# A change to a kernel

A Trainium2 kernel in Tile for eight cores. Each change is traced through the code before it is run; then its result is given, and at the end why.

## The inputs

From the reference program:

~~~python
kernel_name = 'mk_seq_postln_d1_jaxref_r4_035990'
~~~

The reference program's inputs, by name, type and shape, before any split over the cores:

~~~text
L0_attn_x: bfloat16 [16, 512, 256]
L0_attn_Wr: bfloat16 [256, 256]
L0_attn_Wk: bfloat16 [256, 256]
L0_attn_Wv: bfloat16 [256, 256]
L0_attn_Wo: bfloat16 [256, 256]
L0_attn_W1: bfloat16 [1024, 256]
L0_attn_b1: bfloat16 [1024]
L0_attn_W2: bfloat16 [256, 1024]
L0_attn_b2: bfloat16 [256]
L0_attn_ln1_g: bfloat16 [256]
L0_attn_ln1_b: bfloat16 [256]
L0_attn_ln2_g: bfloat16 [256]
L0_attn_ln2_b: bfloat16 [256]
L0_ffn_We: bfloat16 [8, 256, 256]
L0_ffn_be: bfloat16 [8, 256]
L0_ffn_Wg: bfloat16 [256, 8]
L0_ffn_bg: bfloat16 [8]
~~~

## The kernel

This version passes the check below.

~~~python
from concourse import bass, mybir
from concourse.masks import make_identity
from concourse.replica_groups import get_cc_xor_peer_info
F32 = mybir.dt.float32
BF16 = mybir.dt.bfloat16
F16 = mybir.dt.float16
U32 = mybir.dt.uint32
I32 = mybir.dt.int32
ALU = mybir.AluOpType
ACTF = mybir.ActivationFunctionType
PSUM = bass.MemoryType.PSUM
T = 512
D = 256
F = 1024
E = 8
RW = 27
HW = 36
OW = 20
SYNC = 2.0**-10
XS = 1.0 / 64
PAD = 64
EPS = 1e-5
DECAY = 0.9
def input_shard_spec():
    return {"L0_attn_x": (("core_a", "core_b", "hbm"), None, None)}
def kernel(tc, ins, outs):
    nc = tc.nc
    out = outs[0]
    x = ins["L0_attn_x"]
    def g(n):
        return ins["L0_attn_" + n]
    from contextlib import ExitStack
    with ExitStack() as es:
        cp = es.enter_context(tc.tile_pool(name="const", bufs=1))
        st = [es.enter_context(tc.tile_pool(name=f"s{s}", bufs=1)) for s in range(2)]
        pp = [es.enter_context(tc.tile_pool(name=f"ps{s}", bufs=4, space=PSUM)) for s in range(2)]
        def ps(s, shape=(128, 512), dt=F32):
            return pp[s].tile(list(shape), dt, tag="ps", name="ps")
        nc.scalar.preload_act_table_set("natural_log_exp_and_others")
        pid = nc.sync.partition_id()
        xtok = [st[s].tile([128, 4, D], BF16, name="xtok") for s in range(2)]
        nat = {n: cp.tile([128, 2, D], BF16, name="n" + n) for n in ("Wr", "Wk", "Wv", "Wo")}
        def ld_x(eng, s):
            eng.dma_start(out=xtok[s][:], in_=x[s].rearrange("(b p) d -> p b d", p=128))
        def ld_w(eng, n):
            eng.dma_start(out=nat[n][:], in_=g(n)[:, :].rearrange("(m p) d -> p m d", p=128))
        ld_x(nc.sync, 0)
        ld_w(nc.scalar, "Wr")
        ld_w(nc.gpsimd, "Wk")
        ld_w(nc.sync, "Wv")
        ld_x(nc.scalar, 1)
        ld_w(nc.sync, "Wo")
        xpb = [st[s].tile([128, 4, D], BF16, name="xpb") for s in range(2)]
        nW1 = cp.tile([128, 8, D], BF16, name="nW1")
        nc.sync.dma_start(out=nW1[:], in_=g("W1")[:, :].rearrange("(m p) d -> p m d", p=128))
        nW2 = cp.tile([128, 2, F], BF16, name="nW2")
        nc.sync.dma_start(out=nW2[:], in_=g("W2")[:, :].rearrange("(m p) f -> p m f", p=128))
        We = cp.tile([128, 2, E, D], BF16, name="We")
        for k in range(2):
            nc.sync.dma_start(out=We[:, k], in_=ins["L0_ffn_We"][:, k * 128 : (k + 1) * 128, :].rearrange("e p o -> p e o"))
        Wg = cp.tile([128, 2, E], BF16, name="Wg")
        nc.sync.dma_start(out=Wg[:], in_=ins["L0_ffn_Wg"][:, :].rearrange("(k p) e -> p k e", p=128))
        be = cp.tile([8, D], BF16, name="be")
        nc.sync.dma_start(out=be[:], in_=ins["L0_ffn_be"][:, :])
        bg = cp.tile([1, E], BF16, name="bg")
        nc.sync.dma_start(out=bg[:], in_=ins["L0_ffn_bg"][:].unsqueeze(0))
        def colvec(src, n, name, scale=1.0):
            b = cp.tile([128, n], BF16, name=name + "b")
            nc.sync.dma_start(out=b[:], in_=src[:].rearrange("(k p) -> p k", p=128))
            f = cp.tile([128, n], F32, name=name)
            nc.gpsimd.tensor_scalar(out=f[:], in0=b[:], scalar1=scale, scalar2=0.0, op0=ALU.mult, op1=ALU.add)
            return f
        g1c = colvec(g("ln1_g"), 2, "g1c", XS)
        b1c = colvec(g("ln1_b"), 2, "b1c", XS)
        fb1 = colvec(g("b1"), 8, "fb1")
        fb2 = colvec(g("b2"), 2, "fb2")
        g2r = cp.tile([128, D], BF16, name="g2r")
        nc.sync.dma_start(out=g2r[:], in_=g("ln2_g")[:].partition_broadcast(128))
        b2r = cp.tile([128, D], BF16, name="b2r")
        nc.sync.dma_start(out=b2r[:], in_=g("ln2_b")[:].partition_broadcast(128))
        for s in range(2):
            nc.sync.dma_start(out=xpb[s][:], in_=x[s].rearrange("(p b) d -> p b d", b=4))
        idb = cp.tile([128, 128], BF16, name="idb")
        make_identity(nc, idb[:])
        idf = cp.tile([128, 128], F32, name="idf")
        nc.gpsimd.tensor_copy(out=idf[:], in_=idb[:])
        ones1 = cp.tile([1, 128], BF16, name="ones1")
        nc.gpsimd.memset(ones1[:], 1.0)
        decay = cp.tile([128, T], F32, name="decay")
        nc.gpsimd.memset(decay[:], DECAY)
        EX = cp.tile([128, 128], BF16, name="EX")
        nc.gpsimd.tensor_scalar(out=EX[:], in0=idb[:], scalar1=1.0 / XS, scalar2=0.0, op0=ALU.mult, op1=ALU.add)
        epsc = cp.tile([128, 1], F32, name="epsc")
        nc.gpsimd.memset(epsc[:], EPS)
        oneb = cp.tile([128, 1], BF16, name="oneb")
        nc.gpsimd.memset(oneb[:], 1.0)
        iota = cp.tile([128, E], F32, name="iota")
        for e in range(E):
            nc.gpsimd.memset(iota[:, e : e + 1], float(e))
        sel = cp.tile([8, E, 128], BF16, name="sel")
        nc.gpsimd.tensor_copy(out=sel[:], in_=idb[0:8, 0:8].unsqueeze(2).to_broadcast([8, 8, 128]))
        def views(s):
            v = {}
            def raw(name, nbytes):
                return st[s].tile([128, nbytes // 4], F32, name=name)
            bigA, bigB, c8 = raw("bigA", 18432), raw("bigB", 16384), raw("c8", 8192)
            tokA, x3t, xt = raw("tokA", 4096), raw("x3t", 4608), raw("xt", 2048)
            v["X1"] = bigA[:, 0 : 6 * 18 * 32].rearrange("p (m c l) -> p m c l", m=6, l=32)
            v["X2"] = bigA[:].rearrange("p (m c l) -> p m c l", m=8, l=32)
            v["xs"] = bigA[:, 0:4096].bitcast(BF16).rearrange("p (k e t) -> p k e t", k=2, e=E)
            v["W1"] = bigB[:, 0 : 6 * T].rearrange("p (m c l) -> p m c l", m=6, l=32)
            v["W2"] = bigB[:].rearrange("p (m c l) -> p m c l", m=8, l=32)
            v["Gb"] = bigB[:, 0:2048].bitcast(BF16).rearrange("p (e t) -> p e t", e=E)
            v["every"] = [c8[:].bitcast(BF16).rearrange("p (r f) -> p r f", r=8), bigB[:, 2048:4096].bitcast(BF16).rearrange("p (r f) -> p r f", r=8)]
            v["hk"] = c8[:, 0 : 2 * T].rearrange("p (k t) -> p k t", k=2)
            v["s1"] = c8[:].bitcast(BF16).rearrange("p (f t) -> p f t", f=8)
            v["x1n"] = v["t3"] = tokA[:].rearrange("p (b d) -> p b d", b=4)
            v["X3"] = x3t[:].rearrange("p (m c l) -> p m c l", m=2, l=16)
            v["x3"] = x3t[:, 0:1024].rearrange("p (b d) -> p b d", b=4)
            v["xT"] = v["xh"] = xt[:].bitcast(BF16).rearrange("p (k t) -> p k t", k=2)
            v["xl"] = st[s].tile([128, 2, T], BF16, name="xl")[:]
            v["mine"] = st[s].tile([128, 4, D], BF16, name="mine")[:]
            v["W3"] = st[s].tile([128, 2, T // 16, 16], F32, name="W3")[:]
            v["y"] = st[s].tile([128, 2, T], F16, name="y")[:]
            v["sk"] = st[s].tile([128, T], BF16, name="sk")[:]
            v["x1h"] = st[s].tile([128, 2, T], F16, name="x1h")[:]
            v["s2"] = st[s].tile([128, 2, T], BF16, name="s2")[:]
            v["xb"] = st[s].tile([128, 4, D], F32, name="xb")[:]
            small = {}
            def sm(name, shape, dt=F32):
                if name not in small:
                    small[name] = st[s].tile(list(shape), dt, name=name)
                return small[name]
            v["sm"] = sm
            return v
        V = [views(s) for s in range(2)]
        dms = cp.tile([128, 6], F32, name="dms")
        WT = {}
        def evac(i, out, in_):
            if i % 2 == 0:
                nc.vector.tensor_copy(out=out, in_=in_)
            else:
                nc.scalar.copy(out=out, in_=in_)
        def tr_x(s):
            p = ps(s, (128, 2, T), BF16)
            for k in range(2):
                for b in range(4):
                    nc.tensor.transpose(p[:, k, b * 128 : (b + 1) * 128], xtok[s][:, b, k * 128 : (k + 1) * 128], idb[:])
            for k in range(2):
                evac(k, V[s]["xT"][:, k], p[:, k])
        def tr_w(n, s, i, dt=BF16):
            t = cp.tile([128, 2, D], dt, name="T" + n)
            p = ps(s, (128, 2, D), BF16)
            for k in range(2):
                for m in range(2):
                    nc.tensor.transpose(p[:, k, m * 128 : (m + 1) * 128], nat[n][:, m, k * 128 : (k + 1) * 128], idb[:])
            evac(i, t[:], p[:])
            WT[n] = t
        def lif(s, ph, X, Wt, m, L, W, serial, post):
            C = T // L
            sm = V[s]["sm"]
            v, wt, v0 = (sm(n + ph, [128, m, C]) for n in ("v", "wt", "v0"))
            def drive(q):
                return X[:, :, q // L : q // L + C, q % L]
            def reset(out, w):
                nc.vector.scalar_tensor_tensor(out=out, in0=w, scalar=2.0, in1=w, op0=ALU.is_lt, op1=ALU.mult)
            def charge(out, v, x):
                nc.vector.scalar_tensor_tensor(out=out, in0=v, scalar=0.5, in1=x, op0=ALU.mult, op1=ALU.add)
            if serial:
                for t in range(T):
                    w = Wt[:, :, t // L, t % L]
                    xt = X[:, :, (PAD + t) // L, t % L]
                    if t == 0:
                        nc.vector.tensor_copy(out=w, in_=xt)
                    else:
                        reset(v[:, :, 0], Wt[:, :, (t - 1) // L, (t - 1) % L])
                        charge(w, v[:, :, 0], xt)
                post()
                return
            for j in range(1, W + L):
                wp = drive(PAD - W) if j == 1 else (wt[:] if j <= W else Wt[:, :, :, j - 1 - W])
                vv = v0 if j == W else v
                reset(vv[:], wp)
                charge(wt[:] if j < W else Wt[:, :, :, j - W], vv[:], drive(PAD - W + j))
            post()
            ve = sm("ve" + ph, [128, m, C + 1])
            nc.gpsimd.memset(ve[:, :, 0:1], 0.0)
            reset(ve[:, :, 1:], Wt[:, :, :, L - 1])
            nc.vector.tensor_tensor(out=v[:], in0=v0[:], in1=ve[:, :, 0:C], op=ALU.subtract)
            d = s * 3 + int(ph) - 1
            nc.vector.tensor_reduce(out=dms[:, d : d + 1], in_=v[:], op=ALU.max, axis=mybir.AxisListType.XY, apply_absolute_value=True)
        def rstd_of(s, mv, tag, want_nm=True):
            n = mv.shape[1]
            sm = V[s]["sm"]
            r = sm("r" + tag, [128, n])
            ln = sm("ln" + tag, [128, n])
            nc.scalar.activation(out=ln[:], in_=mv[:, :, 1], func=ACTF.Ln, bias=epsc[:], scale=1.0)
            nc.scalar.activation(out=r[:], in_=ln[:], func=ACTF.Exp, scale=-0.5)
            if not want_nm:
                return r, None
            nm = sm("nm" + tag, [128, n])
            nc.vector.scalar_tensor_tensor(out=nm[:], in0=mv[:, :, 0], scalar=-1.0, in1=r[:], op0=ALU.mult, op1=ALU.mult)
            return r, nm
        def stats(s, zs, tag):
            bs = V[s]["sm"]("bs" + tag, [128, 4, 6])
            mv = V[s]["sm"]("mv" + tag, [128, 4, 2])
            for b in range(4):
                nc.vector.bn_stats(out=bs[:, b], in_=zs[b])
                nc.vector.bn_aggr(out=mv[:, b], in_=bs[:, b])
            return mv
        def normalize(b, out, z, mv, r, nm):
            if b % 2:
                nc.scalar.activation(out=out, in_=z, func=ACTF.Identity, scale=r[:, b : b + 1], bias=nm[:, b : b + 1])
            else:
                nc.vector.tensor_scalar(out=out, in0=z, scalar1=mv[:, b, 0:1], scalar2=r[:, b : b + 1], op0=ALU.subtract, op1=ALU.mult)
        def zbanks(s):
            banks = [ps(s), ps(s)]
            return banks, [banks[b // 2][:, (b % 2) * D : (b % 2 + 1) * D] for b in range(4)]
        def add_T(zs, t, ident, first, last, step=1):
            for b in range(4):
                for k in range(2):
                    nc.tensor.matmul(
                        zs[b][:, k * 128 : (k + 1) * 128], lhsT=t[:, k, b * 128 : (b + 1) * 128] if step == 1 else t[:, k, b::4], rhs=ident[:],
                        start=(first and b % 2 == 0 and k == 0), stop=(last and b % 2 == 1 and k == 1), skip_group_check=True,
                    )
        def drive_evac(i, X, f, L, p, scale, bias):
            o = X[:, f, PAD // L :, :]
            pi = p[:].rearrange("p (c l) -> p c l", l=L)
            if i % 2:
                nc.scalar.activation(out=o, in_=pi, func=ACTF.Identity, bias=bias, scale=scale)
            else:
                nc.vector.tensor_scalar(out=o, in0=pi, scalar1=scale, scalar2=bias, op0=ALU.mult, op1=ALU.add)
        def drive1(s):
            X = V[s]["X1"]
            nc.gpsimd.memset(X[:, :, 0 : PAD // 32, :], 0.0)
            for i, n in enumerate(("Wr", "Wk", "Wv")):
                for m in range(2):
                    p = ps(s)
                    for k in range(2):
                        nc.tensor.matmul(p[:], lhsT=WT[n][:, k, m * 128 : (m + 1) * 128], rhs=V[s]["xT"][:, k, :], start=(k == 0), stop=(k == 1))
                    evac(m, X[:, i * 2 + m, 2:, :], p[:].rearrange("p (c l) -> p c l", l=32))
        def body(s, serial):
            v = V[s]
            y, x1h = v["y"], v["x1h"]
            def post1():
                fl = lambda m: v["W1"][:, m].rearrange("p c l -> p (c l)")
                kv, h = v["hk"][:, 0], v["hk"][:, 1]
                for k in range(2):
                    nc.vector.tensor_scalar(out=v["sk"], in0=fl(2 + k), scalar1=2.0, scalar2=None, op0=ALU.is_ge)
                    nc.vector.scalar_tensor_tensor(out=kv, in0=fl(4 + k), scalar=2.0, in1=v["sk"], op0=ALU.is_ge, op1=ALU.mult)
                    nc.vector.tensor_tensor_scan(out=h, data0=decay[:], data1=kv, initial=0.0, op0=ALU.mult, op1=ALU.add)
                    nc.vector.scalar_tensor_tensor(out=y[:, k], in0=fl(k), scalar=2.0, in1=h, op0=ALU.is_ge, op1=ALU.mult)
            lif(s, "1", v["X1"], v["W1"], 6, 32, RW, serial, post1)
            yield
            banks, zs = zbanks(s)
            add_T(zs, v["xT"], idb, True, False)
            for b in range(4):
                for k in range(2):
                    nc.tensor.matmul(zs[b], lhsT=y[:, k, b * 128 : (b + 1) * 128], rhs=WT["Wo"][:, k, :], start=False, stop=(k == 1 and b % 2 == 1), skip_group_check=True)
            mv = stats(s, zs, "1")
            r, nm = rstd_of(s, mv, "1")
            x1n = v["x1n"]
            for b in range(4):
                normalize(b, x1n[:, b], zs[b], mv, r, nm)
            for k in range(2):
                p = ps(s)
                for b in range(4):
                    nc.tensor.transpose(p[:, b * 128 : (b + 1) * 128], x1n[:, b, k * 128 : (k + 1) * 128], idf[:])
                if k:
                    nc.scalar.activation(out=x1h[:, k], in_=p[:], func=ACTF.Identity, scale=g1c[:, k : k + 1], bias=b1c[:, k : k + 1])
                else:
                    nc.vector.tensor_scalar(out=x1h[:, k], in0=p[:], scalar1=g1c[:, k : k + 1], scalar2=b1c[:, k : k + 1], op0=ALU.mult, op1=ALU.add)
            X = v["X2"]
            nc.gpsimd.memset(X[:, :, 0 : PAD // 32, :], 0.0)
            for f in range(8):
                p = ps(s)
                for k in range(2):
                    nc.tensor.matmul(p[:], lhsT=W1T[:, k, f * 128 : (f + 1) * 128], rhs=x1h[:, k, :], start=(k == 0), stop=(k == 1))
                drive_evac(f, X, f, 32, p, 1.0 / XS, fb1[:, f : f + 1])
            def post2():
                for f in range(8):
                    nc.vector.tensor_scalar(out=v["s1"][:, f], in0=v["W2"][:, f].rearrange("p c l -> p (c l)"), scalar1=2.0, scalar2=None, op0=ALU.is_ge)
            lif(s, "2", X, v["W2"], 8, 32, HW, serial, post2)
            yield
            X = v["X3"]
            nc.gpsimd.memset(X[:, :, 0 : PAD // 16, :], 0.0)
            for m in range(2):
                p = ps(s)
                for f in range(8):
                    nc.tensor.matmul(p[:], lhsT=W2T[:, f, m * 128 : (m + 1) * 128], rhs=v["s1"][:, f, :], start=(f == 0), stop=(f == 7))
                drive_evac(m, X, m, 16, p, 1.0, fb2[:, m : m + 1])
            def post3():
                for m in range(2):
                    nc.vector.tensor_scalar(out=v["s2"][:, m], in0=v["W3"][:, m].rearrange("p c l -> p (c l)"), scalar1=2.0, scalar2=None, op0=ALU.is_ge)
            lif(s, "3", X, v["W3"], 2, 16, OW, serial, post3)
        def lockstep(gens):
            gens = list(gens)
            while gens:
                gens = [t for t in gens if next(t, "end") != "end"]
        tr_x(0)
        tr_w("Wr", 0, 0)
        tr_w("Wk", 1, 1)
        tr_w("Wv", 0, 0)
        drive1(0)
        tr_x(1)
        drive1(1)
        tr_w("Wo", 0, 1)
        W1T = cp.tile([128, 2, F], BF16, name="W1T")
        for k in range(2):
            p = ps(1, (128, F), BF16)
            for m in range(8):
                nc.tensor.transpose(p[:, m * 128 : (m + 1) * 128], nW1[:, m, k * 128 : (k + 1) * 128], idb[:])
            nc.scalar.copy(out=W1T[:, k, :], in_=p[:])
        W2T = cp.tile([128, 8, D], BF16, name="W2T")
        for h in range(2):
            p = ps(1, (128, 4, D), BF16)
            for f in range(4):
                for m in range(2):
                    ff = h * 4 + f
                    nc.tensor.transpose(p[:, f, m * 128 : (m + 1) * 128], nW2[:, m, ff * 128 : (ff + 1) * 128], idb[:])
            nc.scalar.copy(out=W2T[:, h * 4 : (h + 1) * 4, :], in_=p[:])
        for s in range(2):
            for b in range(4):
                nc.gpsimd.tensor_tensor(out=V[s]["xb"][:, b], in0=xpb[s][:, b], in1=b2r[:], op=ALU.add)
        def tail(s):
            sm = V[s]["sm"]
            t3, x3, xh, xl = (V[s][n] for n in ("t3", "x3", "xh", "xl"))
            banks, zs = zbanks(s)
            add_T(zs, V[s]["x1h"], EX, True, False, 4)
            add_T(zs, V[s]["s2"], idb, False, True, 4)
            mv = stats(s, zs, "2")
            r, nm = rstd_of(s, mv, "2", False)
            yield
            for b in range(4):
                nc.vector.scalar_tensor_tensor(out=t3[:, b], in0=zs[b], scalar=mv[:, b, 0:1], in1=g2r[:], op0=ALU.subtract, op1=ALU.mult)
            for b in range(4):
                nc.vector.scalar_tensor_tensor(out=t3[:, b], in0=t3[:, b], scalar=r[:, b : b + 1], in1=V[s]["xb"][:, b], op0=ALU.mult, op1=ALU.add)
            mv = stats(s, [t3[:, b] for b in range(4)], "3")
            r, nm = rstd_of(s, mv, "3")
            yield
            for b in range(4):
                normalize(b, x3[:, b], t3[:, b], mv, r, nm)
            yield
            for k in range(2):
                p = ps(s)
                for b in range(4):
                    nc.tensor.transpose(p[:, b * 128 : (b + 1) * 128], x3[:, b, k * 128 : (k + 1) * 128], idf[:])
                nc.scalar.copy(out=xh[:, k], in_=p[:])
                nc.vector.tensor_tensor(out=xl[:, k], in0=p[:], in1=xh[:, k], op=ALU.subtract)
            yield
            lp = ps(s, (128, 4, E))
            for b in range(4):
                tok = slice(b * 128, (b + 1) * 128)
                for i, xx in enumerate((xh, xl)):
                    for k in range(2):
                        nc.tensor.matmul(lp[:, b], lhsT=xx[:, k, tok], rhs=Wg[:, k, :], start=(i == 0 and k == 0), stop=False)
                nc.tensor.matmul(lp[:, b], lhsT=ones1[:], rhs=bg[:], start=False, stop=True)
            lg = sm("lg", [128, 4, E])
            nc.vector.tensor_copy(out=lg[:], in_=lp[:])
            mx, ix = sm("mx", [128, 4, 8]), sm("ix", [128, 4, 8], U32)
            for b in range(4):
                nc.vector.max(out=mx[:, b], in_=lg[:, b])
            dd, ee = sm("dd", [128, 4]), sm("ee", [128, 4])
            nc.vector.tensor_tensor(out=dd[:], in0=mx[:, :, 1], in1=mx[:, :, 0], op=ALU.subtract)
            nc.scalar.activation(out=ee[:], in_=dd[:], func=ACTF.Exp)
            for b in range(4):
                nc.vector.max_index(out=ix[:, b], in_max=mx[:, b], in_values=lg[:, b])
            yield
            ixf = sm("ixf", [128, 4, 2])
            nc.vector.tensor_copy(out=ixf[:], in_=ix[:, :, 0:2])
            G = sm("G", [128, 2, 4, E])
            for i in range(2):
                nc.vector.tensor_tensor(out=G[:, i], in0=iota[:].unsqueeze(1).to_broadcast([128, 4, E]), in1=ixf[:, :, i : i + 1].to_broadcast([128, 4, E]), op=ALU.is_equal)
            gt, den = sm("gt", [128, 4, 2]), sm("den", [128, 4])
            nc.vector.tensor_scalar(out=den[:], in0=ee[:], scalar1=1.0, scalar2=None, op0=ALU.add)
            nc.vector.reciprocal(out=gt[:, :, 0], in_=den[:])
            nc.vector.tensor_tensor(out=gt[:, :, 1], in0=gt[:, :, 0], in1=ee[:], op=ALU.mult)
            for i in range(2):
                nc.vector.tensor_tensor(out=G[:, i], in0=G[:, i], in1=gt[:, :, i : i + 1].to_broadcast([128, 4, E]), op=ALU.mult)
            nc.vector.tensor_tensor(out=G[:, 0], in0=G[:, 0], in1=G[:, 1], op=ALU.add)
            p = ps(s, (8, 512))
            for b in range(4):
                nc.tensor.transpose(p[:, b * 128 : (b + 1) * 128], G[:, 0, b, :], idf[:])
            GT = sm("GT", [8, T], BF16)
            nc.scalar.copy(out=GT[:], in_=p[:])
            yield
            Gb, xs = V[s]["Gb"], V[s]["xs"]
            for e in range(E):
                p = ps(s)
                nc.tensor.matmul(p[:], lhsT=sel[:, e, :], rhs=GT[:], start=True, stop=True)
                nc.scalar.copy(out=Gb[:, e, :], in_=p[:])
                for k in range(2):
                    eng = nc.gpsimd if (k == 1 and e % 3 == 2) else nc.vector
                    eng.tensor_tensor(out=xs[:, k, e, :], in0=xh[:, k, :], in1=Gb[:, e, :], op=ALU.mult)
            yield
            if "z4" not in V[s]:
                V[s]["z4"] = zbanks(s)
            zs = V[s]["z4"][1]
            add_T(zs, xh, idb, True, False)
            add_T(zs, xl, idb, False, False)
            for b in range(4):
                tok = slice(b * 128, (b + 1) * 128)
                nc.tensor.matmul(zs[b], lhsT=GT[:, tok], rhs=be[:], start=False, stop=False, skip_group_check=True)
                for e in range(E):
                    for k in range(2):
                        nc.tensor.matmul(zs[b], lhsT=xs[:, k, e, tok], rhs=We[:, k, e, :], start=False, stop=(e == 7 and k == 1 and b % 2 == 1), skip_group_check=True)
        def norm4(s, h):
            sm = V[s]["sm"]
            zs, mine = V[s]["z4"][1], V[s]["mine"]
            bs, mv = sm(f"bs4{h}", [128, 2, 6]), sm(f"mv4{h}", [128, 2, 2])
            for i in range(2):
                nc.vector.bn_stats(out=bs[:, i], in_=zs[2 * h + i])
                nc.vector.bn_aggr(out=mv[:, i], in_=bs[:, i])
            r, nm = rstd_of(s, mv, f"4{h}")
            for i in range(2):
                normalize(i, mine[:, 2 * h + i], zs[2 * h + i], mv, r, nm)
        def whole(s, serial):
            yield from body(s, serial)
            yield
            yield from tail(s)
            if s == 0:
                yield
                for h in range(2):
                    norm4(s, h)
        run = [whole(s, False) for s in range(2)]
        for _ in range(3):
            for t in run:
                next(t)
        bad = cp.tile([128, 6], BF16, name="bad")
        nc.vector.tensor_scalar(out=bad[:], in0=dms[:], scalar1=SYNC, scalar2=None, op0=ALU.is_gt)
        p = ps(0, (1, 6))
        nc.tensor.matmul(p[0:1, :], lhsT=oneb[:], rhs=bad[:], start=True, stop=True)
        flag = cp.tile([1, 1], I32, name="flag")
        nc.vector.tensor_reduce(out=flag[:], in_=p[0:1, :], op=ALU.max, axis=mybir.AxisListType.X)
        flag = nc.values_load(flag[0:1, 0:1], engines=[mybir.EngineType.PE, mybir.EngineType.DVE, mybir.EngineType.Activation, mybir.EngineType.Pool])
        lockstep(run)
        with tc.If(flag != 0):
            for s in range(2):
                tr_x(s)
                drive1(s)
            lockstep(whole(s, True) for s in range(2))
        pieces = [(s, h) for s in range(2) for h in range(2)]
        for h in range(2):
            norm4(1, h)
        def part(s, h):
            return V[s]["mine"][:, 2 * h : 2 * h + 2].rearrange("p b d -> p (b d)")
        ev = [V[s]["every"][h] for s, h in pieces]
        with tc.collective(replica_groups=[list(range(8))], shared_outs=ev, sems=4) as cc:
            for arm in tc.SwitchCoreId([mybir.EngineType.Pool], n=128):
                me = arm.logical % 8
                if me:
                    root = get_cc_xor_peer_info(arm.logical, me)
                    for i, (s, h) in enumerate(pieces):
                        cc.remote_dma(ev[i][:, me, :], part(s, h), remote_sem=cc.sems[i], pid=root.peer_pid, routing_id=root.peer_routing_id, dma_engine_mask=root.peer_dma_mask)
                else:
                    cc.wait_entry_barrier(synchronizes=ev)
                    for i in range(4):
                        n = sum(get_cc_xor_peer_info(arm.logical ^ c, c).peer_dma_mask.bit_count() for c in range(1, 8))
                        cc.wait_inc(cc.sems[i], n, acquire=[ev[i]])
        o = out[:, :, :].rearrange("(r s) (p b) d -> s p r (b d)", s=2, p=128)
        with tc.If(pid == 0):
            for i, (s, h) in enumerate(pieces):
                cols = slice(h * 2 * D, (h + 1) * 2 * D)
                nc.sync.dma_start(out=o[s][:, 0, cols], in_=part(s, h))
                nc.sync.dma_start(out=o[s][:, 1:8, cols], in_=ev[i][:, 1:8, :])
~~~

## The check

Each version is built for the chip and then run in the instruction-level simulator with its race detector on. The run must end, and the outputs must be finite and agree with the reference within bounds. A version can fail by a data race, a semaphore race, a deadlock, NaN or inf, wrong values, a read of memory that it has not written, or a refusal by the build. The simulator fills memory that was never written with NaN and refuses most reads of bytes that still belong to an earlier tile. Tile gives a tile its slot at its first write; tiles of one tag take their slots in the order in which the code first writes them, while other ready work may be reordered; a deadlock over slots is found when the kernel is built.

## Change 1, to the kernel above

~~~diff
--- before.py
+++ after.py
@@ -33,26 +33,30 @@
     with ExitStack() as es:
         cp = es.enter_context(tc.tile_pool(name="const", bufs=1))
         st = [es.enter_context(tc.tile_pool(name=f"s{s}", bufs=1)) for s in range(2)]
-        pp = [es.enter_context(tc.tile_pool(name=f"ps{s}", bufs=4, space=PSUM)) for s in range(2)]
+        pp = [es.enter_context(tc.tile_pool(name="ps", bufs=7, space=PSUM))] * 2
+        pj = es.enter_context(tc.tile_pool(name="psj", bufs=1, space=PSUM))
         def ps(s, shape=(128, 512), dt=F32):
             return pp[s].tile(list(shape), dt, tag="ps", name="ps")
         nc.scalar.preload_act_table_set("natural_log_exp_and_others")
         pid = nc.sync.partition_id()
         xtok = [st[s].tile([128, 4, D], BF16, name="xtok") for s in range(2)]
-        nat = {n: cp.tile([128, 2, D], BF16, name="n" + n) for n in ("Wr", "Wk", "Wv", "Wo")}
+        every = [cp.tile([128, 8, 2 * D], BF16, name=f"every{i}") for i in range(4)]
+        wide = every[0][:].rearrange("p r f -> p (r f)")
+        nat = {n: wide[:, i * 512 : (i + 1) * 512].rearrange("p (m d) -> p m d", m=2) for i, n in enumerate(("Wr", "Wk", "Wv", "Wo"))}
         def ld_x(eng, s):
             eng.dma_start(out=xtok[s][:], in_=x[s].rearrange("(b p) d -> p b d", p=128))
         def ld_w(eng, n):
-            eng.dma_start(out=nat[n][:], in_=g(n)[:, :].rearrange("(m p) d -> p m d", p=128))
+            eng.dma_start(out=nat[n], in_=g(n)[:, :].rearrange("(m p) d -> p m d", p=128))
         ld_x(nc.sync, 0)
         ld_w(nc.scalar, "Wr")
         ld_w(nc.gpsimd, "Wk")
         ld_w(nc.sync, "Wv")
         ld_x(nc.scalar, 1)
         ld_w(nc.sync, "Wo")
-        xpb = [st[s].tile([128, 4, D], BF16, name="xpb") for s in range(2)]
-        nW1 = cp.tile([128, 8, D], BF16, name="nW1")
-        nc.sync.dma_start(out=nW1[:], in_=g("W1")[:, :].rearrange("(m p) d -> p m d", p=128))
+        c8 = [st[s].tile([128, 2048], F32, name="c8") for s in range(2)]
+        xpb = [c8[s][:, 0:512].bitcast(BF16).rearrange("p (b d) -> p b d", b=4) for s in range(2)]
+        nW1 = wide[:, 2048:4096].rearrange("p (m d) -> p m d", m=8)
+        nc.sync.dma_start(out=nW1, in_=g("W1")[:, :].rearrange("(m p) d -> p m d", p=128))
         nW2 = cp.tile([128, 2, F], BF16, name="nW2")
         nc.sync.dma_start(out=nW2[:], in_=g("W2")[:, :].rearrange("(m p) f -> p m f", p=128))
         We = cp.tile([128, 2, E, D], BF16, name="We")
@@ -79,7 +83,7 @@
         b2r = cp.tile([128, D], BF16, name="b2r")
         nc.sync.dma_start(out=b2r[:], in_=g("ln2_b")[:].partition_broadcast(128))
         for s in range(2):
-            nc.sync.dma_start(out=xpb[s][:], in_=x[s].rearrange("(p b) d -> p b d", b=4))
+            nc.sync.dma_start(out=xpb[s], in_=x[s].rearrange("(p b) d -> p b d", b=4))
         idb = cp.tile([128, 128], BF16, name="idb")
         make_identity(nc, idb[:])
         idf = cp.tile([128, 128], F32, name="idf")
@@ -90,6 +94,8 @@
         nc.gpsimd.memset(decay[:], DECAY)
         EX = cp.tile([128, 128], BF16, name="EX")
         nc.gpsimd.tensor_scalar(out=EX[:], in0=idb[:], scalar1=1.0 / XS, scalar2=0.0, op0=ALU.mult, op1=ALU.add)
+        warm = cp.tile([128, T], BF16, name="warm")
+        nc.gpsimd.memset(warm[:], 0.0)
         epsc = cp.tile([128, 1], F32, name="epsc")
         nc.gpsimd.memset(epsc[:], EPS)
         oneb = cp.tile([128, 1], BF16, name="oneb")
@@ -103,25 +109,24 @@
             v = {}
             def raw(name, nbytes):
                 return st[s].tile([128, nbytes // 4], F32, name=name)
-            bigA, bigB, c8 = raw("bigA", 18432), raw("bigB", 16384), raw("c8", 8192)
-            tokA, x3t, xt = raw("tokA", 4096), raw("x3t", 4608), raw("xt", 2048)
+            bigA, bigB = raw("bigA", 18432), raw("bigB", 16384)
+            tokA, xt, yt = raw("tokA", 4096), raw("xt", 2048), raw("yt", 2048)
             v["X1"] = bigA[:, 0 : 6 * 18 * 32].rearrange("p (m c l) -> p m c l", m=6, l=32)
             v["X2"] = bigA[:].rearrange("p (m c l) -> p m c l", m=8, l=32)
+            v["X3"] = bigA[:, 0:1152].rearrange("p (m c l) -> p m c l", m=2, l=16)
+            v["x3"] = bigA[:, 2048:3072].rearrange("p (b d) -> p b d", b=4)
             v["xs"] = bigA[:, 0:4096].bitcast(BF16).rearrange("p (k e t) -> p k e t", k=2, e=E)
             v["W1"] = bigB[:, 0 : 6 * T].rearrange("p (m c l) -> p m c l", m=6, l=32)
             v["W2"] = bigB[:].rearrange("p (m c l) -> p m c l", m=8, l=32)
-            v["Gb"] = bigB[:, 0:2048].bitcast(BF16).rearrange("p (e t) -> p e t", e=E)
-            v["every"] = [c8[:].bitcast(BF16).rearrange("p (r f) -> p r f", r=8), bigB[:, 2048:4096].bitcast(BF16).rearrange("p (r f) -> p r f", r=8)]
-            v["hk"] = c8[:, 0 : 2 * T].rearrange("p (k t) -> p k t", k=2)
-            v["s1"] = c8[:].bitcast(BF16).rearrange("p (f t) -> p f t", f=8)
+            v["W3"] = bigB[:, 0:1024].rearrange("p (m c l) -> p m c l", m=2, l=16)
+            v["Gb"] = bigB[:, 2048:4096].bitcast(BF16).rearrange("p (e t) -> p e t", e=E)
+            v["hk"] = c8[s][:, 0 : 2 * T].rearrange("p (k t) -> p k t", k=2)
+            v["s1"] = c8[s][:].bitcast(BF16).rearrange("p (f t) -> p f t", f=8)
             v["x1n"] = v["t3"] = tokA[:].rearrange("p (b d) -> p b d", b=4)
-            v["X3"] = x3t[:].rearrange("p (m c l) -> p m c l", m=2, l=16)
-            v["x3"] = x3t[:, 0:1024].rearrange("p (b d) -> p b d", b=4)
             v["xT"] = v["xh"] = xt[:].bitcast(BF16).rearrange("p (k t) -> p k t", k=2)
-            v["xl"] = st[s].tile([128, 2, T], BF16, name="xl")[:]
+            v["y"] = yt[:].bitcast(F16).rearrange("p (k t) -> p k t", k=2)
+            v["xl"] = yt[:].bitcast(BF16).rearrange("p (k t) -> p k t", k=2)
             v["mine"] = st[s].tile([128, 4, D], BF16, name="mine")[:]
-            v["W3"] = st[s].tile([128, 2, T // 16, 16], F32, name="W3")[:]
-            v["y"] = st[s].tile([128, 2, T], F16, name="y")[:]
             v["sk"] = st[s].tile([128, T], BF16, name="sk")[:]
             v["x1h"] = st[s].tile([128, 2, T], F16, name="x1h")[:]
             v["s2"] = st[s].tile([128, 2, T], BF16, name="s2")[:]
@@ -422,6 +427,11 @@
                 yield
                 for h in range(2):
                     norm4(s, h)
+        anchors = []
+        def anchor(src, n):
+            a = cp.tile([128, 1], BF16, name=f"anchor{len(anchors)}")
+            nc.gpsimd.tensor_copy(out=a[:], in_=src)
+            anchors.append((a, n))
         run = [whole(s, False) for s in range(2)]
         for _ in range(3):
             for t in run:
@@ -433,7 +443,33 @@
         flag = cp.tile([1, 1], I32, name="flag")
         nc.vector.tensor_reduce(out=flag[:], in_=p[0:1, :], op=ALU.max, axis=mybir.AxisListType.X)
         flag = nc.values_load(flag[0:1, 0:1], engines=[mybir.EngineType.PE, mybir.EngineType.DVE, mybir.EngineType.Activation, mybir.EngineType.Pool])
+        sm = [V[s]["sm"] for s in range(2)]
+        anchor(V[0]["W3"][:, 0, 0, 12:13], 2)
+        for t in run:
+            next(t)
+        anchor(sm[0]("mv2", [128, 4, 2])[:, 3, 0:1], 8)
+        for t in run:
+            next(t)
+            s = run.index(t)
+            anchor(V[s]["t3"][:, 0, 0:1], 6)
+            anchor(V[s]["t3"][:, 3, 0:1], 8)
+        for t in run:
+            next(t)
+        for t in run:
+            next(t)
+            s = run.index(t)
+            anchor(V[s]["xl"][:, 1, 0:1], 6)
+        for t in run:
+            next(t)
+            s = run.index(t)
+            anchor(sm[s]("mx", [128, 4, 8])[:, 3, 0:1], 8)
+        for t in run:
+            next(t)
         lockstep(run)
+        junk = pj.tile([1, 512], F32, name="junk")
+        for a, n in anchors:
+            for _ in range(n):
+                nc.tensor.matmul(junk[:], lhsT=a[:], rhs=warm[:], start=True, stop=True)
         with tc.If(flag != 0):
             for s in range(2):
                 tr_x(s)
@@ -444,7 +480,7 @@
             norm4(1, h)
         def part(s, h):
             return V[s]["mine"][:, 2 * h : 2 * h + 2].rearrange("p b d -> p (b d)")
-        ev = [V[s]["every"][h] for s, h in pieces]
+        ev = [t[:] for t in every]
         with tc.collective(replica_groups=[list(range(8))], shared_outs=ev, sems=4) as cc:
             for arm in tc.SwitchCoreId([mybir.EngineType.Pool], n=128):
                 me = arm.logical % 8
~~~

### Trace

1. The diff, hunk by hunk.
 - PSUM: two pools of 4 banks become one pool of 7 (tag "ps", both streams) plus `psj` with 1.
 - `every` becomes four [128, 8, 512] BF16 tiles. `nat` and `nW1` become views of `every[0]`, and `xpb` becomes a view of `c8`.
 - `warm` is added, [128, 512] BF16.
 - `views`: X3 and x3 move into bigA, W3 into bigB, and Gb moves to the upper half of bigB. y and xl share `yt`.
 - `anchor` is added: a Pool copy of one column.
 - The second half of the run is stepped by hand with anchors. Then come `junk` matmuls.
 - `ev` becomes the four new tiles.

2. PSUM total: 7 + 1 = 8 banks. `junk` is [1, 512] F32, which is 2 KiB, one bank. It fits exactly.

3. Can the shared seven slots deadlock? The long-lived tiles are the `z4` pairs. `V[0]["z4"]` and `V[1]["z4"]` are first written before the `tc.If`. The If rewrites them (`if "z4" not in V[s]` is false there), and `norm4(1, h)` reads z4 of stream 1 after it. So 4 slots are held through the If and 3 are left.
 - Body chunk two inside the If: `zbanks` takes 2 and each transpose `p` takes 1, so 3 suffice. The two banks are freed by the normalize calls, which need no later "ps" tile.
 - First tail chunk: stream 0 takes 2, stream 1's first bank takes the third, and stream 1's second bank finds none free. Code order places stream 0's t3 reads after that point.

4. Do stream 0's banks free without stream 1's second bank? Their last readers are `in0=zs[b]` in the first t3 loop, which needs `mv` of stream 0 and `g2r` and writes tokA. tokA's old readers are transposes into earlier, already written tiles. None depends on stream 1. First writes within the tag keep code order, but the ready DVE reads may go ahead of the blocked matmul. Slot 0 comes free and the fourth tile gets it. There is no cycle, only a stall.

5. Before the If: tail chunk one needs 4 of 7. Later p tiles are short-lived, then z4 takes 2 + 2. The `p` for `bad` is read once by the reduce. With four z4 banks held, norm4(0) needs no new bank. No shortage arises.

6. Accumulation bits: each `add_T(..., True, ...)` sets start on the first matmul of each bank (`b % 2 == 0 and k == 0`), and a bank still holds one tile. Sharing the pool mixes no two open groups in a bank. `junk` uses start=True on its own bank.

7. Views by numbers. `wide` has 4096 elements: nat 0..2047 (4 × 512), nW1 2048..4095 (8 × 256). The DMA loads write all of it before the transposes read it. `tr_w` and the W1T transposes lie outside the If, so nothing needs these weights again.
 - `xpb`: 512 fp32 words are 1024 BF16 = 4 × 256. Its reads, the Pool adds into `xb`, stand in the code before `run` starts, and `hk`/`s1` write c8 only inside the run and the later fallback. That WAR lies on one tile, `c8[s]`, so Tile tracks it. The fallback uses `xb`, not `xpb`.

8. bigA: X3 is 2·36·16 = 1152 words, and 36·16 = 576 = PAD + T. Does the X3 memset hit live X2? lif 2's reads of X2 come earlier in code and on the same tile, so it waits. x3 at 2048..3071 is written after lif 3. `xs` covers 0..4095 but is written after x3's transposes. bigA holds 4608 words.

9. bigB: W3 is 0..1023, written in lif 3. W2's last readers are post2 and the `reset(ve...)` of lif 2, both earlier. Gb at words 2048..4095 is 8·512 BF16 and is clear of W3. The anchor on `W3[:, 0, 0, 12:13]` reads column 12, written at j = 20 + 12 = 32, and j runs to 35. It is written before the read.

10. yt: y is F16, 2·512, read by the Wo matmuls in body chunk two. xl is written four tail chunks later and read up to z4. In the fallback, y is rewritten after the outer reads of xl. Tracked on one tile.

11. Stepping: three earlier rounds leave `whole` at the yield after `body`. Next 4 is stats "2", so `mv2` exists for its anchor. Next 5 is t3, 6 is x3, 7 is xh/xl, 8 is lg and mx, 9 is GT. The `mv2` and `mx` lookups return existing tiles with real writers. Generator 1 still has Gb and z4 left, so no bare `next` meets its end. `lockstep(run)` finishes both.

12. Anchors: sources are SBUF views of [128, 1], legal on Pool, which cannot reach PSUM. There are 1 + 1 + 4 + 2 + 2 = 10 with distinct names, all finite. The junk matmul has lhsT [128, 1], rhs [128, 512], both BF16, and output [1, 512]. `warm` is zeroed by a memset. A Pool copy waiting on DVE adds a stall; its producers precede it in code, so no loop forms.

13. Space per partition, tiles rounded to 32 B.
 - Const: 40192 − 8192 (nat, nW1) + 32768 + 1024 + 320 = 66112.
 - Each stream's large tiles: 77312 − 2048 (xpb) − 4608 (x3t) − 2048 (xl) − 4096 (W3) − 2048 (y) + 2048 (yt) = 64512. Small: 4704 (lif) + 384 + 192 (stats) + 448 (rstd) + 1824 (gate) = 7552. Sum 72064, twice is 144128.
 - Total 210240. The Trainium skill's SBUF page gives about 208 KiB usable, leaving about 2,600 bytes. The net growth over the passing version is only the 320 bytes of anchors.

14. Collective: are `every[1..3]` read unwritten? Root reads `ev[i][:, 1:8, :]`, the rows that the seven peers send. Row 0 is never read. `wait_inc(..., acquire=[ev[i]])` precedes the stores. Could a peer overwrite `every[0]` while root still transposes nat? The tile is in `shared_outs` and `synchronizes=ev`, and those transposes lie far earlier on the same tile. How the collective treats a tile with no local write before it is not in the printed lines. Its declaration as an out and the remote writes are the only printed accesses, and every core runs the same allocation.

15. Weighing: no fault was followed to a failure. The riskiest new access is stream 1's second tail bank inside the If with three free slots. `in0=zs[b]` of stream 0, ready without it, closes that. Next are the fresh `every` tiles and the margin of about 2,600 bytes. The forecast is that the run ends with matching outputs.

Verdict before the run: it passes the check (chance of passing: 79 in 100).

### Result

The version passed the check.

## Why change 1 passed

A near version deadlocked:

~~~text
concourse.bass_interp.DeadlockException: Deadlock detected!
Tile ps_5182 (needed by I-5187, InstMatmult from kernel.py::227) is waiting for a slot of tag 'ps' (without tag= or offset=, a tile's tag is its name) of pool 'ps1' (bufs=3); all of that tag's slots are held by ps_1756, ps_1757, ps_5181.
If the tiles on a line above must be live at the same time, raise bufs= for their tag or give some of them another tag.
Core 0, ins I-5188, InstMatmult from kernel.py::227 deadlocked waiting for instruction I-5187, InstMatmult from kernel.py::227 to start in instruction I-5188
[cut]
~~~

From that version to this one:

~~~diff
--- before.py
+++ after.py
@@ -34,5 +34,5 @@
         cp = es.enter_context(tc.tile_pool(name="const", bufs=1))
         st = [es.enter_context(tc.tile_pool(name=f"s{s}", bufs=1)) for s in range(2)]
-        pp = [es.enter_context(tc.tile_pool(name=f"ps{s}", bufs=4 - s, space=PSUM)) for s in range(2)]
+        pp = [es.enter_context(tc.tile_pool(name="ps", bufs=7, space=PSUM))] * 2
         pj = es.enter_context(tc.tile_pool(name="psj", bufs=1, space=PSUM))
         def ps(s, shape=(128, 512), dt=F32):
~~~

The easiest place to break is the fallback under `tc.If(flag != 0)`. Both `z4` pairs are written before it. `if "z4" not in V[s]` keeps the same tiles in use there, and `norm4(1, h)` reads stream 1's pair after the If. Four PSUM slots are therefore taken, and every `zbanks(s)` needs two more.

The line that keeps it right is `pp = [...(name="ps", bufs=7, space=PSUM)] * 2`: 7 − 4 leaves three slots that either stream may use. A body pair plus one transpose tile fits. In the tail, stream 0 takes two and stream 1's first bank takes the third. Stream 0's t3 reads depend on nothing of stream 1, so they can run and free a slot.

The near version had `bufs=4 - s`, so stream 1 had three slots of its own. Its message lists `ps_1756`, `ps_1757` and `ps_5181` as holders while `ps_5182` waits in pool `ps1`. The first two are likely `V[1]["z4"]`, the other two a fallback `zbanks(1)` pair, likely the body's. `add_T` writes both banks, and in the body the first cannot be freed early: `normalize` reads it only after `rstd_of` has the statistics of all four blocks, so of both banks. But 3 − 2 leaves one, and no reordering frees a `z4` slot. That a tile waits for a free slot of its tag comes from the message; that it does so at its first write is stated under the check.

On a chip. No chip run of this version is shown, and a pass in the simulator leaves that open.

The trace in hindsight. The forecast was right. Steps 3 and 4 decided it: four slots held by `z4`, three left, and stream 0's t3 reads free a bank without stream 1's second one. No step that the forecast rests on is false; only step 14 misstates the printed accesses to the `every` tiles, since the stores to `out` read them as well. The byte sum in step 13 recounts to 210240, with about 2,600 to spare and a net growth of 320.

Step 14 left open how the collective treats a tile with no local write before it, which the printed code does not show; the pass settles, for the simulator, that the `every` tiles are accepted. It also settles the doubts about shared slots and space. The near run stopped at a pair with one slot left for it; with three, the body pair of step 3 fits with one to spare, so the tail pairs, which ask for four, remain the tighter place, as step 15 ranks them.

To carry over. When a change redivides PSUM slots between streams, count the tiles that stay live across an If, here the two `z4` pairs, and check that each pool still has room inside it for a full `zbanks` pair; when the pool is shared, check also that the other stream's readers can run and free a slot.
